# A change to a kernel

A Trainium2 kernel in raw Bass for eight cores. Each change is traced through the code before it is run; then its result is given, and at the end why.

## The inputs

From the reference program:

~~~python
kernel_name = 'mk_adj_resnorm_d1_adj_r2_348090'
_drawn_inputs = setup_inputs
def setup_inputs(seed: int=0):
    np.random.seed(seed)
    _w = jnp.asarray
    def _rec_inputs():
        import jax
        import jax.numpy as jnp
        _gk = jax.random.key(seed)
        x = -9.806e-05 + 1 * jax.random.normal(jax.random.fold_in(_gk, 1), (8192, 128), jnp.float32)
        _w = (1.0 + jnp.arange(8192, dtype=jnp.float32)) ** (-0.5)
        _w = _w / _w.mean()
        _pij = jnp.clip(0.00195312 * _w[:, None] * _w[None, :], 0.0, 1.0)
        _a = jax.random.uniform(jax.random.fold_in(_gk, 2), (8192, 8192)) < _pij
        _a = jnp.logical_or(_a, jnp.eye(8192, dtype=bool))
        _af = _a.astype(jnp.float32)
        adj = _af
        return (x, adj)
    x, adj = _rec_inputs()
    def _L0_gnn_setup():
        import jax, jax.numpy as jnp
        import numpy as np
        N, F_IN, HEADS, F_OUT = (2048, 128, 4, 32)
        DENSITY = 0.05
        key = jax.random.key(seed)
        k_x, k_adj, k_w, k_as, k_ad, k_b = jax.random.split(key, 6)
        x = jax.random.normal(k_x, (N, F_IN), dtype=jnp.float32)
        adj = (jax.random.uniform(k_adj, (N, N)) < DENSITY).astype(jnp.float32)
        adj = jnp.maximum(adj, jnp.eye(N, dtype=jnp.float32))
        weight = jax.random.normal(k_w, (HEADS * F_OUT, F_IN), dtype=jnp.float32) * 0.1
        att_src = jax.random.normal(k_as, (1, HEADS, F_OUT), dtype=jnp.float32) * 0.1
        att_dst = jax.random.normal(k_ad, (1, HEADS, F_OUT), dtype=jnp.float32) * 0.1
        bias = jax.random.normal(k_b, (HEADS * F_OUT,), dtype=jnp.float32) * 0.1
        return {'x': x, 'adj_matrix': adj, 'weight': weight, 'att_src': att_src, 'att_dst': att_dst, 'bias': bias}
    _L0_gnn_all = _L0_gnn_setup()
    _L0_gnn_in = {k: v for k, v in _L0_gnn_all.items() if k in ('weight', 'att_src', 'att_dst', 'bias')}
    del _L0_gnn_all
    return {'x': x, 'adj': adj, 'L0_gnn_weight': _L0_gnn_in['weight'], 'L0_gnn_att_src': _L0_gnn_in['att_src'], 'L0_gnn_att_dst': _L0_gnn_in['att_dst'], 'L0_gnn_bias': _L0_gnn_in['bias']}
def setup_inputs(seed=0):
    import zlib
    import numpy as np
    out = dict(_drawn_inputs(seed))
    spreads = {}
    factors = {}
    for name, (base, spread) in spreads.items():
        noise = np.random.default_rng([zlib.crc32(name.encode()), seed]).standard_normal(out[name].shape)
        drawn = base * np.exp(spread * noise) if base else spread * noise
        out[name] = jnp.asarray(drawn.astype(out[name].dtype))
    for name, factor in factors.items():
        out[name] = (out[name] * factor).astype(out[name].dtype)
    return out
~~~

## The kernel

This version passes the check below.

~~~python
from contextlib import ExitStack
import numpy as np
import concourse.bass as bass
from concourse import mybir
ALU = mybir.AluOpType
ACT = mybir.ActivationFunctionType
AX = mybir.AxisListType
F32 = mybir.dt.float32
F16 = mybir.dt.float16
BF16 = mybir.dt.bfloat16
F8 = mybir.dt.float8e4
P = 128
NCORES = 8
ADJ8 = 1.875
STEEP = 2.0 ** 30
FEATURE_SCALE = 2.0 ** 15
LEAK = 0.2
EPS = 1e-5
TPB = 4
RING = 16
ROUND = 4
CHUNK = 8
PIECE = 8
VALS = 3
EARLY_STEPS = 4
HIGH_LAG = 2
EDGES_LAG = 2
LAST_PART = 2
LAST_BY_TILE = 8
EMPTIED = {3: (0,), 4: (1,), 5: (2,), 6: (3,)}
AFTER_SUMS = (20, 26, 32)
CUT = 2.0 ** -6
GROUPS = ((0, 1), (1, 2), (2, 4), (4, 8))
PE_ORDER = "p0 s0 d0 d1 s1 d2 s2 d3 s3 s4 s5 s6 s7 t p1 b p2 p3 p4 p5 p6 p7".split()
ACT_ORDER = "S p0 d0 d1 c0 d2 c1 d3 c2 c3 E p1 e0 q p2 p3 h0 p4 h1 e1 p5 p6 e2 p7 e3 S".split()
DVE_ORDER = "l0 l1 t0 l2 l3 l4 l5 l6 l7 a c0 b c1 g c2 c3 w0 m0 m1 t1 r1 k0 w1 t2 r2 c4 c5 w2 t3 r3 c6 w3".split()
VECTOR_EARLY = 7
PREPARED = 2
FIRST_HEADS = (2, 2, 2, 2, 1, 1, 2, 2)
ACT_HEADS = ((2, 2, 2, 2, 2, 2, 2, 3), (2, 2, 3))
def gat_resnorm(nc, xT, x_own, adj, w_nat_in, w_t_in, att_src, att_dst, bias, out):
    K, N = xT.shape
    ND = x_own.shape[0]
    HEADS, FO = att_src.shape[1], att_src.shape[2]
    HF = HEADS * FO
    EXT = HF + 2 * HEADS
    NT, DT = N // P, ND // P
    IB, NB = TPB * P, DT // TPB
    NR, NCH, NPIECE = NT // ROUND, NT // CHUNK, 2 * NT // PIECE
    ALL = NB * NT
    V = FO + 1
    HALF = 2 * V
    SPAN = 2 * HALF
    PARTS = 3 * HEADS
    SUMS = PARTS * V
    BANK = 512
    PER_BANK = BANK // EXT
    NH = ND // BANK
    assert K == P and HF == P and ND == CHUNK * P and HEADS == 4 and SUMS <= BANK and 2 * TPB == 8 and IB == BANK
    assert NCH == 8 and HEADS * NT <= 256 and EXT <= 136
    assert RING == NCH * NB and NT % RING == 0 and RING % ROUND == 0
    with ExitStack() as ctx:
        def sb(name, shape, dt=F32):
            return ctx.enter_context(nc.sbuf_tensor(name, shape, dt))
        def sem(name):
            return ctx.enter_context(nc.semaphore(name))
        ps = ctx.enter_context(nc.psum_tensor("ps", [P, 8, BANK], F32))
        feat = sb("feat", [P, NT, HEADS, SPAN], F16)
        adj_f = sb("adj_f", [P, RING, IB])
        masks = sb("masks", [P, RING, IB])
        hs = sb("hs", [P, NT, EXT])
        d_rows = sb("d_rows", [P, HEADS, ND])
        val = sb("val", [P, VALS, PIECE * HF])
        s_all = sb("s_all", [P, NT, HEADS])
        wgt = sb("wgt", [P, 2, NT, HEADS])
        wgt_n = sb("wgt_n", [P, 2, NT, HEADS])
        w_s16 = sb("w_s16", [P, HEADS], BF16)
        w_abs = sb("w_abs", [P, HF + HEADS])
        x_max = sb("x_max", [P, NCH])
        size_w = sb("size_w", [P, HEADS])
        slack_w = sb("slack_w", [P, HEADS])
        ref_s = sb("ref_s", [P, HEADS])
        d_rel = sb("d_rel", [P, DT, HEADS])
        q_own = sb("q_own", [P, DT, HEADS])
        part_max = sb("part_max", [P, HEADS + 1])
        row_max = sb("row_max", [HEADS + 1, 1])
        diag_max = sb("diag_max", [HEADS + 1, HEADS + 1])
        glob = sb("glob", [P, HEADS + 1])
        head_size = sb("head_size", [P, HEADS])
        inv_size = sb("inv_size", [P, HEADS])
        ident = sb("ident", [P, P])
        ones = sb("ones", [P, P])
        head_mask = sb("head_mask", [P, HEADS])
        w_nat = sb("w_nat", [P, K])
        att = sb("att", [P, 2])
        att_cols = sb("att_cols", [P, 8])
        w_ext = sb("w_ext", [P, EXT])
        w_rep = sb("w_rep", [P, HEADS, P])
        xb = sb("xb", [P, DT, HF])
        bias_rows = sb("bias_rows", [P, HF])
        inv_den = sb("inv_den", [P, DT, HEADS])
        stats = sb("stats", [P, DT, 6])
        mean_var = sb("mean_var", [P, DT, 2])
        var_eps = sb("var_eps", [P, DT])
        rstd = sb("rstd", [P, DT])
        minus_half = sb("minus_half", [P, DT])
        x_cols = adj_f[:, :, :].rearrange("p (c r) n -> p c (r n)", c=NCH)
        x16 = adj_f[:, :, :].bitcast(BF16).rearrange("p (c r) (n k) -> p c (r n) k", c=NCH, k=2)[:, :, :, 1]
        h_of = hs[:, :, 0:HF].rearrange("p t (h f) -> p t h f", h=HEADS)
        s_of = hs[:, :, HF:HF + HEADS]
        d_of = hs[:, 0:DT, HF + HEADS:EXT]
        LATE = HEADS * V
        hs_flat = hs[:, :, :].rearrange("p t k -> p (t k)")
        part = lambda n, width: hs_flat[:, n * TPB * LATE:n * TPB * LATE + TPB * width]
        sums = part(0, SUMS).rearrange("p (t q v) -> p t q v", t=TPB, v=V)
        main = part(3, LATE).rearrange("p (t h v) -> p t h v", t=TPB, h=HEADS)
        tail = part(4, LATE).rearrange("p (t h v) -> p t h v", t=TPB, h=HEADS)
        y = part(5, 2 * HF).rearrange("p (b t k) -> p b t k", b=2, t=TPB)
        by_head = sums[:, :, 0:2 * HEADS, :].rearrange("p t (h q) v -> p t h q v", q=2)
        m_f8 = masks[:, :, :].bitcast(F8).rearrange("p r (n h) -> p r n h", h=4)
        a_f8 = adj_f[:, :, :].bitcast(F8).rearrange("p r (n h) -> p r n h", h=4)
        rough = ps[:, 7, 0:HEADS * NT]
        att_psum = ps[:, 7, 0:2 * HEADS]
        w_sums = ps[:, 6, 0:HF + HEADS]
        max_rows = ps[0:HEADS + 1, 6, 0:P]
        max_all = ps[:, 6, P:P + HEADS + 1]
        w_in = sem("w_in")
        att_in = sem("att_in")
        x_in = [sem(f"x_in{c}") for c in range(NCH)]
        own_in = sem("own_in")
        consts = sem("consts")
        w_psum = sem("w_psum")
        w_ready = sem("w_ready")
        att_ready = sem("att_ready")
        rel_ready = sem("rel_ready")
        d_rel_ready = sem("d_rel_ready")
        q_ready = sem("q_ready")
        proj_psum = sem("proj_psum")
        hs_copied = sem("hs_copied")
        d_psum = sem("d_psum")
        d_copied = sem("d_copied")
        x_maxed = sem("x_maxed")
        rough_psum = sem("rough_psum")
        s_ready = sem("s_ready")
        prep = sem("prep")
        max_psum = sem("max_psum")
        exps = sem("exps")
        wgt_ready = sem("wgt_ready")
        val_ready = sem("val_ready")
        high_done = sem("high_done")
        rest_done = sem("rest_done")
        den_done = sem("den_done")
        adj_in = [sem(f"adj_in{r}") for r in range(RING // ROUND)]
        cmp_s = sem("cmp_s")
        cmp_v = sem("cmp_v")
        masks_ready = sem("masks_ready")
        tile_used = sem("tile_used")
        sums_done = sem("sums_done")
        psum_free = sem("psum_free")
        epi = sem("epi")
        xb_ready = sem("xb_ready")
        mv_ready = sem("mv_ready")
        rstd_step = sem("rstd_step")
        norm_done = sem("norm_done")
        stored = sem("stored")
        def group_of(jt):
            return next(g for g, (first, end) in enumerate(GROUPS) if first * CHUNK <= jt < end * CHUNK)
        def act_heads(i):
            if i < len(FIRST_HEADS):
                return FIRST_HEADS[i]
            of_block = ACT_HEADS[i // NT]
            return of_block[i % len(of_block)]
        PARTS_OF = [[slice(0, TPB)]] * (NB - 1) + [[slice(t, t + LAST_PART) for t in range(0, TPB, LAST_PART)]]
        FIRST_PART = [sum(len(p) for p in PARTS_OF[:b]) for b in range(NB)]
        def emptied_after(i):
            if i < NT:
                return ()
            return EMPTIED.get(i % NT, ())
        def piece(n):
            return slice(n // 2 * PIECE, (n // 2 + 1) * PIECE), n % 2, val[:, n % VALS, :].rearrange(
                "p (t h f) -> p t h f", t=PIECE, h=HEADS)
        def columns(tiles, level, kind):
            first = kind * HALF + level * V
            return feat[:, tiles, :, first:first + FO]
        def pieces_at(i):
            if i % (PIECE // 2) or i < EARLY_STEPS:
                return ()
            n = PREPARED + (i - EARLY_STEPS) // (PIECE // 2)
            return (n,) if n < NPIECE else ()
        block = ctx.enter_context(nc.Block())
        @block.sync
        def _(sp):
            sp.dma_start(w_nat[:, :], w_nat_in).then_inc(w_in, 16)
            sp.dma_start(w_ext[:, 0:HF], w_t_in).then_inc(w_in, 16)
            for c in range(NCH):
                sp.dma_start(x_cols[:, c, :], xT[:, c * CHUNK * P:(c + 1) * CHUNK * P]).then_inc(x_in[c], 16)
            def store(b, p):
                tiles = PARTS_OF[b][p]
                first = (b * TPB + tiles.start) * P
                sp.wait_ge(norm_done, FIRST_PART[b] + p + 1)
                sp.dma_start(out[first:first + (tiles.stop - tiles.start) * P, :].rearrange("(t p) k -> p t k", p=P),
                             y[:, b % 2, tiles, :]).then_inc(stored, 16)
            for r in range(NB * NR):
                b, jt = divmod(r * ROUND, NT)
                slot = r * ROUND % RING
                if r < RING // ROUND:
                    sp.wait_ge(proj_psum, (r + 1) * ROUND * NCH // RING)
                    sp.wait_ge(x_maxed, (r + 1) * ROUND * NCH // RING)
                    sp.wait_ge(rough_psum, (r + 1) * ROUND * NCH // RING)
                    if r == 0:
                        sp.wait_ge(d_psum, HEADS * NH)
                else:
                    sp.wait_ge(tile_used, (r + 1) * ROUND - RING)
                sp.dma_start(adj_f[:, slot:slot + ROUND, :],
                             adj[jt * P:(jt + ROUND) * P, b * IB:(b + 1) * IB].rearrange("(j p) n -> p j n", p=P)
                             ).then_inc(adj_in[slot // ROUND], 16)
            for b in range(NB):
                for p in range(len(PARTS_OF[b])):
                    store(b, p)
            sp.wait_ge(stored, 16 * (FIRST_PART[NB - 1] + len(PARTS_OF[NB - 1])))
        @block.gpsimd
        def _(gp):
            gp.memset(ident[:, :], 0.0).then_inc(consts, 1)
            gp.memset(head_mask[:, :], 0.0).then_inc(consts, 1)
            gp.memset(ones[:, :], 1.0).then_inc(consts, 1)
            gp.memset(minus_half[:, :], -0.5).then_inc(consts, 1)
            gp.wait_ge(consts, 4)
            gp.affine_select(out=head_mask[:, :], in_=head_mask[:, :], compare_op=ALU.is_gt, fill=1.0,
                             base=0, pattern=[[FO, HEADS]], channel_multiplier=-1).then_inc(consts, 1)
            gp.affine_select(out=ident[:, :], in_=ident[:, :], compare_op=ALU.not_equal, fill=1.0,
                             base=0, pattern=[[-1, P]], channel_multiplier=1).then_inc(consts, 1)
            gp.wait_ge(consts, 6)
            gp.affine_select(out=head_mask[:, :], in_=head_mask[:, :], compare_op=ALU.is_gt, fill=0.0,
                             base=FO, pattern=[[FO, HEADS]], channel_multiplier=-1).then_inc(consts, 1)
            gp.wait_ge(own_in, 32)
            gp.tensor_tensor(xb[:, :, :], xb[:, :, :],
                             bias_rows[:, :].rearrange("p (a n) -> p a n", a=1).to_broadcast([P, DT, HF]),
                             ALU.add).then_inc(xb_ready, 1)
            for n in range(NPIECE):
                tiles, kind, v = piece(n)
                gp.wait_ge(high_done, n + 1)
                gp.tensor_tensor(columns(tiles, 1, kind), v, columns(tiles, 0, kind), ALU.subtract).then_inc(rest_done, 1)
            for b in range(NB):
                for p, tiles in enumerate(PARTS_OF[b]):
                    k = FIRST_PART[b] + p
                    gp.wait_ge(mv_ready, k + 1)
                    gp.tensor_scalar(var_eps[:, tiles], mean_var[:, tiles, 1], EPS, 1.0, ALU.add, ALU.mult).then_inc(rstd_step, 1)
                    gp.wait_ge(rstd_step, 2 * k + 1)
                    gp.tensor_tensor(rstd[:, tiles], var_eps[:, tiles], minus_half[:, tiles], ALU.pow).then_inc(rstd_step, 1)
        @block.tensor
        def _(pe):
            pe.wait_ge(w_in, 32)
            pe.wait_ge(att_ready, 1)
            pe.matmul(att_psum, w_nat[:, :], att_cols[:, :], start=True, stop=True).then_inc(w_psum, 1)
            pe.wait_ge(w_ready, 3)
            pe.matmul(w_sums, ones[:, :], w_abs[:, :], start=True, stop=True).then_inc(w_psum, 1)
            def rough_terms(c):
                pe.wait_ge(x_in[c], 16)
                if c == 0:
                    pe.wait_ge(w_ready, 4)
                for t in range(CHUNK):
                    place = (c * CHUNK + t) * HEADS
                    mm = pe.matmul(rough[:, place:place + HEADS], x16[:, c, t * P:(t + 1) * P], w_s16[:, :],
                                   start=True, stop=True)
                mm.then_inc(rough_psum, 1)
            def project(c):
                pe.wait_ge(x_in[c], 16)
                if c == 1:
                    pe.wait_ge(d_copied, HEADS * NH)
                if c >= 2:
                    pe.wait_ge(hs_copied, c - 1)
                for t in range(CHUNK):
                    bank, place = 3 * (c % 2) + t // PER_BANK, t % PER_BANK * EXT
                    mm = pe.matmul(ps[:, bank, place:place + EXT], x_cols[:, c, t * P:(t + 1) * P], w_ext[:, :],
                                   start=True, stop=True)
                mm.then_inc(proj_psum, 1)
            def destination_rows(h):
                for half in range(NH):
                    n = h * NH + half
                    if n >= 3:
                        pe.wait_ge(d_copied, n - 2)
                    pe.matmul(ps[:, 3 + n % 3, :], w_rep[:, h, :], x_cols[:, 0, half * BANK:(half + 1) * BANK],
                              start=True, stop=True).then_inc(d_psum, 1)
            def turn_largest(_):
                pe.wait_ge(prep, 2)
                pe.transpose(max_rows, part_max[:, :], ident[:, :]).then_inc(max_psum, 1)
            def spread_largest(_):
                pe.wait_ge(prep, 4)
                pe.matmul(max_all, ones[0:HEADS + 1, :], diag_max[:, :], start=True, stop=True).then_inc(max_psum, 1)
            for what in PE_ORDER:
                {"s": rough_terms, "p": project, "d": destination_rows, "t": turn_largest, "b": spread_largest}[what[0]](
                    int(what[1:] or 0))
            def products(b, jt, t):
                slot, nodes = jt % RING, slice(t * P, (t + 1) * P)
                first, last = jt == 0, jt == NT - 1
                for h in range(3):
                    pe.matmul(ps[:, 2 * t, h * SPAN:(h + 1) * SPAN], m_f8[:, slot, nodes, h], feat[:, jt, h, :],
                              start=first and h == 0, stop=last and h == 2, skip_group_check=True)
                pe.matmul(ps[:, 2 * t + 1, 0:SPAN], m_f8[:, slot, nodes, 3], feat[:, jt, 3, :],
                          start=first, stop=False, skip_group_check=True)
                mm = pe.matmul(ps[:, 2 * t + 1, SPAN:SPAN + HEADS * HALF], a_f8[:, slot, nodes, 3],
                               feat[:, jt, :, HALF:SPAN], start=False, stop=last, skip_group_check=True)
                if last:
                    mm.then_inc(sums_done, 1)
                elif t == TPB - 1:
                    mm.then_inc(tile_used, 1)
            def tile_ready(b, jt):
                if jt % ROUND == 0:
                    pe.wait_ge(masks_ready, b * NR + jt // ROUND + 1)
                if b == 0 and jt % PIECE == 0:
                    pe.wait_ge(rest_done, 2 * (jt // PIECE) + 2)
                    for g, (first, _) in enumerate(GROUPS):
                        if jt == first * CHUNK:
                            pe.wait_ge(den_done, 2 * (g + 1))
            pe.wait_ge(hs_copied, NCH)
            pe.wait_ge(prep, 5)
            for b in range(NB):
                by_tile = LAST_BY_TILE if b == NB - 1 else ROUND
                for t in range(TPB):
                    if b > 0:
                        pe.wait_ge(psum_free, (b - 1) * TPB + t + 1)
                    for jt in range(ROUND):
                        if t == 0:
                            tile_ready(b, jt)
                        products(b, jt, t)
                    if b > 0 and t == 0:
                        pe.wait_ge(sums_done, b * TPB)
                        pe.sem_inc(tile_used, 1)
                for jt in range(ROUND, NT - by_tile):
                    tile_ready(b, jt)
                    for t in range(TPB):
                        products(b, jt, t)
                for t in range(TPB):
                    for jt in range(NT - by_tile, NT):
                        if t == 0:
                            tile_ready(b, jt)
                        products(b, jt, t)
        @block.scalar
        def _(act):
            with nc.allow_non_contiguous_dma(reason="two columns of 128 values"):
                act.dma_start(att[:, 0:1], att_src.rearrange("a h (f o) -> (a h f) o", o=1)).then_inc(att_in, 16)
                act.dma_start(att[:, 1:2], att_dst.rearrange("a h (f o) -> (a h f) o", o=1)).then_inc(att_in, 16)
            def compare(i):
                b, jt = divmod(i, NT)
                if i >= RING:
                    act.wait_ge(tile_used, i - RING + 1)
                if b == 0:
                    act.wait_ge(s_ready, group_of(jt) + 1)
                if i < CHUNK:
                    act.wait_ge(d_copied, act_heads(i) * NH)
                if i == CHUNK:
                    act.wait_ge(d_copied, HEADS * NH)
                for h in range(act_heads(i)):
                    op = act.activation(m_f8[:, i % RING, :, h], d_rows[:, h, b * IB:(b + 1) * IB], ACT.Sigmoid,
                                        bias=s_all[:, jt, h:h + 1], saturate=False)
                op.then_inc(cmp_s, 1)
            def high(n):
                tiles, kind, v = piece(n)
                act.wait_ge(val_ready, n + 1)
                act.activation(columns(tiles, 0, kind), v, ACT.Copy).then_inc(high_done, 1)
            def copy_projected(c):
                act.wait_ge(proj_psum, c + 1)
                for b, first in enumerate(range(0, CHUNK, PER_BANK)):
                    n = min(PER_BANK, CHUNK - first)
                    op = act.activation(hs[:, c * CHUNK + first:c * CHUNK + first + n, :],
                                        ps[:, 3 * (c % 2) + b, 0:n * EXT].rearrange("p (t k) -> p t k", t=n), ACT.Copy)
                op.then_inc(hs_copied, 1)
            def copy_row(h):
                for half in range(NH):
                    n = h * NH + half
                    act.wait_ge(d_psum, n + 1)
                    act.activation(d_rows[:, h, half * BANK:(half + 1) * BANK], ps[:, 3 + n % 3, :],
                                   ACT.Copy).then_inc(d_copied, 1)
            def exponentials(g):
                tiles = slice(GROUPS[g][0] * CHUNK, GROUPS[g][1] * CHUNK)
                act.wait_ge(rel_ready, g + 1)
                act.activation(wgt[:, 0, tiles, :], s_of[:, tiles, :], ACT.Exp, scale=1.0 / STEEP)
                act.activation(wgt[:, 1, tiles, :], s_of[:, tiles, :], ACT.Exp, scale=LEAK / STEEP).then_inc(exps, 1)
            def own_exponentials(_):
                act.wait_ge(d_rel_ready, 1)
                act.activation(q_own[:, :, :], d_rel[:, :, :], ACT.Exp, scale=(1.0 - LEAK) / STEEP).then_inc(q_ready, 1)
            act.dma_start(xb[:, :, :], x_own.rearrange("(t p) k -> p t k", p=P)).then_inc(own_in, 16)
            act.dma_start(bias_rows[:, :], bias.rearrange("(a n) -> a n", a=1).to_broadcast([P, HF])).then_inc(own_in, 16)
            def load_table(func):
                return lambda _: act.preload_act_table(func)
            for what in ACT_ORDER:
                {"S": load_table(ACT.Sigmoid), "E": load_table(ACT.Exp), "p": copy_projected, "d": copy_row,
                 "e": exponentials, "q": own_exponentials, "h": high, "c": compare}[what[0]](int(what[1:] or 0))
            for i in range(EARLY_STEPS, ALL):
                compare(i)
                for n in pieces_at(i - HIGH_LAG):
                    high(n)
        @block.vector
        def _(dve):
            dve.wait_ge(att_in, 32)
            dve.wait_ge(consts, 7)
            dve.tensor_scalar(att_cols[:, 0:HEADS], head_mask[:, :], att[:, 0:1], STEEP, ALU.mult, ALU.mult)
            dve.tensor_scalar(att_cols[:, HEADS:8], head_mask[:, :], att[:, 1:2], STEEP, ALU.mult, ALU.mult).then_inc(att_ready, 1)
            dve.wait_ge(w_psum, 1)
            dve.wait_ge(w_in, 32)
            dve.tensor_copy(w_ext[:, HF:EXT], att_psum).then_inc(w_ready, 1)
            dve.tensor_copy(w_s16[:, :], att_psum[:, 0:HEADS]).then_inc(w_ready, 1)
            dve.wait_ge(w_ready, 1)
            dve.tensor_reduce(w_abs[:, :], w_ext[:, 0:HF + HEADS].rearrange("p (k o) -> p k o", o=1), AX.X, ALU.max,
                              apply_absolute_value=True).then_inc(w_ready, 1)
            dve.tensor_copy(w_rep[:, :, :], att_psum[:, HEADS:8].rearrange("p (h o) -> p h o", o=1)
                            .to_broadcast([P, HEADS, P])).then_inc(w_ready, 1)
            dve.wait_ge(w_psum, 2)
            dve.tensor_reduce(size_w[:, :], w_sums[:, 0:HF].rearrange("p (h f) -> p h f", h=HEADS), AX.X, ALU.max)
            dve.tensor_scalar(slack_w[:, :], w_sums[:, HF:HF + HEADS], CUT, None, ALU.mult).then_inc(w_ready, 1)
            def compare(i):
                b, jt = divmod(i, NT)
                if i >= RING:
                    dve.wait_ge(tile_used, i - RING + 1)
                if b == 0:
                    dve.wait_ge(s_ready, group_of(jt) + 1)
                if i == 0:
                    dve.wait_ge(d_copied, HEADS * NH)
                for h in range(act_heads(i), HEADS):
                    op = dve.tensor_scalar(m_f8[:, i % RING, :, h], d_rows[:, h, b * IB:(b + 1) * IB],
                                           s_all[:, jt, h:h + 1], 0.0, ALU.add, ALU.is_gt, saturate=False)
                op.then_inc(cmp_v, 1)
            def keep_edges(r):
                first = r * ROUND
                slots = slice(first % RING, first % RING + ROUND)
                dve.wait_ge(cmp_v, first + ROUND)
                dve.wait_ge(cmp_s, first + ROUND)
                dve.wait_ge(adj_in[first % RING // ROUND], 16 * (first // RING + 1))
                dve.tensor_tensor(masks[:, slots, :], masks[:, slots, :], adj_f[:, slots, :], ALU.min).then_inc(masks_ready, 1)
            def multiply(n):
                tiles, kind, v = piece(n)
                if n >= VALS:
                    dve.wait_ge(rest_done, n - VALS + 1)
                dve.tensor_tensor(v, h_of[:, tiles, :, :],
                                  wgt_n[:, kind, tiles, :].rearrange("p t (h o) -> p t h o", o=1)
                                  .to_broadcast([P, PIECE, HEADS, FO]), ALU.mult).then_inc(val_ready, 1)
            def terms(g):
                tiles = slice(GROUPS[g][0] * CHUNK, GROUPS[g][1] * CHUNK)
                dve.wait_ge(hs_copied, GROUPS[g][1])
                dve.tensor_copy(s_all[:, tiles, :], s_of[:, tiles, :]).then_inc(s_ready, 1)
            def relative(g):
                n = (GROUPS[g][1] - GROUPS[g][0]) * CHUNK
                tiles = slice(GROUPS[g][0] * CHUNK, GROUPS[g][1] * CHUNK)
                dve.wait_ge(s_ready, g + 1)
                dve.tensor_tensor(s_of[:, tiles, :], s_all[:, tiles, :],
                                  ref_s[:, :].rearrange("p (a h) -> p a h", a=1).to_broadcast([P, n, HEADS]),
                                  ALU.subtract).then_inc(rel_ready, 1)
            def weights(g):
                n = (GROUPS[g][1] - GROUPS[g][0]) * CHUNK
                tiles = slice(GROUPS[g][0] * CHUNK, GROUPS[g][1] * CHUNK)
                last = feat[:, tiles, :, :].rearrange("p t h (k c) -> p k t h c", k=2)
                dve.wait_ge(exps, g + 1)
                for kind in range(2):
                    op = dve.scalar_tensor_tensor(out=wgt_n[:, kind, tiles, :], in0=wgt[:, kind, tiles, :],
                                                  scalar=FEATURE_SCALE,
                                                  in1=inv_size[:, :].rearrange("p (a h) -> p a h", a=1)
                                                  .to_broadcast([P, n, HEADS]), op0=ALU.mult, op1=ALU.mult)
                op.then_inc(wgt_ready, 1)
                for kind in range(2):
                    op = dve.tensor_scalar(last[:, kind, :, :, FO], wgt[:, kind, tiles, :], FEATURE_SCALE, None, ALU.mult)
                op.then_inc(den_done, 1)
                dve.wait_ge(den_done, 2 * g + 1)
                for kind in range(2):
                    op = dve.scalar_tensor_tensor(out=last[:, kind, :, :, V + FO], in0=wgt[:, kind, tiles, :],
                                                  scalar=FEATURE_SCALE, in1=last[:, kind, :, :, FO],
                                                  op0=ALU.mult, op1=ALU.subtract)
                op.then_inc(den_done, 1)
                dve.wait_ge(wgt_ready, g + 1)
            def largest(c):
                dve.wait_ge(x_in[c], 16)
                dve.tensor_reduce(x_max[:, c:c + 1], x_cols[:, c, :], AX.X, ALU.max,
                                  apply_absolute_value=True).then_inc(x_maxed, 1)
            def maxima(_):
                dve.wait_ge(rough_psum, NCH)
                dve.tensor_reduce(part_max[:, 0:HEADS], rough.rearrange("p (t h) -> p h t", h=HEADS), AX.X,
                                  ALU.max).then_inc(prep, 1)
                dve.wait_ge(x_maxed, NCH)
                dve.tensor_reduce(part_max[:, HEADS:HEADS + 1], x_max[:, :], AX.X, ALU.max).then_inc(prep, 1)
            def maxima_of_all(_):
                dve.wait_ge(max_psum, 1)
                dve.tensor_reduce(row_max[:, :], max_rows, AX.X, ALU.max).then_inc(prep, 1)
                dve.wait_ge(prep, 3)
                dve.tensor_scalar(diag_max[:, :], ident[0:HEADS + 1, 0:HEADS + 1], row_max[:, 0:1], None,
                                  ALU.mult).then_inc(prep, 1)
            def references(_):
                dve.wait_ge(max_psum, 2)
                dve.tensor_copy(glob[:, :], max_all).then_inc(prep, 1)
                dve.wait_ge(prep, 5)
                dve.wait_ge(w_ready, 5)
                dve.scalar_tensor_tensor(out=ref_s[:, :], in0=slack_w[:, :], scalar=glob[:, HEADS:HEADS + 1],
                                         in1=glob[:, 0:HEADS], op0=ALU.mult, op1=ALU.add).then_inc(prep, 1)
                dve.tensor_scalar(head_size[:, :], size_w[:, :], glob[:, HEADS:HEADS + 1], 1e-30, ALU.mult,
                                  ALU.max).then_inc(prep, 1)
                dve.wait_ge(prep, 7)
                relative(0)
                dve.reciprocal(inv_size[:, :], head_size[:, :]).then_inc(prep, 1)
                dve.tensor_tensor(d_rel[:, :, :], d_of, ref_s[:, :].rearrange("p (a h) -> p a h", a=1)
                                  .to_broadcast([P, DT, HEADS]), ALU.add).then_inc(d_rel_ready, 1)
                dve.wait_ge(prep, 8)
            for what in DVE_ORDER:
                {"t": terms, "r": relative, "w": weights, "m": multiply, "c": compare, "k": keep_edges,
                 "l": largest, "a": maxima, "b": maxima_of_all, "g": references}[what[0]](int(what[1:] or 0))
            def take_sums(b, t):
                dve.wait_ge(sums_done, b * TPB + t + 1)
                for bank in range(2):
                    q = slice(PARTS // 2 * bank, PARTS // 2 * (bank + 1))
                    op = dve.tensor_reduce(sums[:, t, q, :],
                                           ps[:, 2 * t + bank, 0:SUMS].rearrange("p (q l v) -> p q v l", l=2, v=V),
                                           AX.X, ALU.add)
                op.then_inc(psum_free, 1)
            EPI = 8
            def attention(b, p):
                tiles, k = PARTS_OF[b][p], FIRST_PART[b] + p
                n = tiles.stop - tiles.start
                dve.wait_ge(psum_free, b * TPB + tiles.stop)
                if k == 0:
                    dve.wait_ge(q_ready, 1)
                for t in range(tiles.start, tiles.stop):
                    op = dve.scalar_tensor_tensor(out=tail[:, t, :, :], in0=sums[:, t, 2 * HEADS:PARTS, :],
                                                  scalar=1.0 / ADJ8, in1=by_head[:, t, :, 1, :],
                                                  op0=ALU.mult, op1=ALU.subtract)
                op.then_inc(epi, 1)
                for t in range(tiles.start, tiles.stop):
                    op = dve.tensor_tensor(main[:, t, :, :], by_head[:, t, :, 0, :],
                                           q_own[:, b * TPB + t, :].rearrange("p (h o) -> p h o", o=1)
                                           .to_broadcast([P, HEADS, V]), ALU.mult)
                op.then_inc(epi, 1)
                dve.wait_ge(epi, k * EPI + 2)
                dve.tensor_tensor(main[:, tiles, :, :], main[:, tiles, :, :], tail[:, tiles, :, :],
                                  ALU.add).then_inc(epi, 1)
                dve.wait_ge(epi, k * EPI + 3)
                dve.reciprocal(inv_den[:, tiles, :], main[:, tiles, :, FO]).then_inc(epi, 1)
                dve.wait_ge(epi, k * EPI + 4)
                dve.tensor_tensor(inv_den[:, tiles, :], inv_den[:, tiles, :],
                                  head_size[:, :].rearrange("p (a h) -> p a h", a=1).to_broadcast([P, n, HEADS]),
                                  ALU.mult).then_inc(epi, 1)
                dve.wait_ge(epi, k * EPI + 5)
                dve.tensor_tensor(y[:, b % 2, tiles, :].rearrange("p t (h f) -> p t h f", h=HEADS),
                                  main[:, tiles, :, 0:FO],
                                  inv_den[:, tiles, :].rearrange("p t (h o) -> p t h o", o=1)
                                  .to_broadcast([P, n, HEADS, FO]), ALU.mult).then_inc(epi, 1)
            def residual_stats(b, p):
                tiles, k = PARTS_OF[b][p], FIRST_PART[b] + p
                if k == 0:
                    dve.wait_ge(xb_ready, 1)
                dve.wait_ge(epi, k * EPI + 6)
                own = slice(b * TPB + tiles.start, b * TPB + tiles.stop)
                dve.tensor_tensor(y[:, b % 2, tiles, :], y[:, b % 2, tiles, :], xb[:, own, :], ALU.add).then_inc(epi, 1)
                dve.wait_ge(epi, k * EPI + 7)
                for t in range(tiles.start, tiles.stop):
                    op = dve.bn_stats(stats[:, t, :], y[:, b % 2, t, :])
                op.then_inc(epi, 1)
                dve.wait_ge(epi, k * EPI + 8)
                if b > 0 and p == 0:
                    dve.wait_ge(rstd_step, 2 * k)
                for t in range(tiles.start, tiles.stop):
                    op = dve.bn_aggr(mean_var[:, t, :], stats[:, t, :])
                op.then_inc(mv_ready, 1)
            def normalise(b, p):
                tiles, k = PARTS_OF[b][p], FIRST_PART[b] + p
                dve.wait_ge(rstd_step, 2 * k + 2)
                for t in range(tiles.start, tiles.stop):
                    op = dve.tensor_scalar(y[:, b % 2, t, :], y[:, b % 2, t, :], mean_var[:, t, 0:1], rstd[:, t:t + 1],
                                           ALU.subtract, ALU.mult)
                op.then_inc(norm_done, 1)
            for i in range(EARLY_STEPS, ALL):
                if i >= VECTOR_EARLY:
                    compare(i)
                if i % ROUND == EDGES_LAG - 1 and i >= EARLY_STEPS + ROUND:
                    keep_edges(i // ROUND - 1)
                for n in pieces_at(i):
                    multiply(n)
                for t in emptied_after(i):
                    take_sums(i // NT - 1, t)
                if i // NT > 0:
                    if i % NT == AFTER_SUMS[0]:
                        attention(i // NT - 1, 0)
                    if i % NT == AFTER_SUMS[1]:
                        residual_stats(i // NT - 1, 0)
                    if i % NT == AFTER_SUMS[2]:
                        normalise(i // NT - 1, 0)
            keep_edges(NB * NR - 1)
            b, parts = NB - 1, PARTS_OF[NB - 1]
            for p, tiles in enumerate(parts):
                for t in range(tiles.start, tiles.stop):
                    take_sums(b, t)
                attention(b, p)
                residual_stats(b, p)
            for p in range(len(parts)):
                normalise(b, p)
def kernel(x, adj, L0_gnn_weight, L0_gnn_att_src, L0_gnn_att_dst, L0_gnn_bias):
    import concourse.bacc as bacc
    from concourse.bass_utils import run_bass_kernel_spmd
    x, adj, weight = np.asarray(x), np.asarray(adj), np.asarray(L0_gnn_weight)
    rows = x.shape[0] // NCORES
    shared = {"in_w_nat": weight, "in_w_t": np.ascontiguousarray(weight.T), "in_att_src": np.asarray(L0_gnn_att_src),
              "in_att_dst": np.asarray(L0_gnn_att_dst), "in_bias": np.asarray(L0_gnn_bias)}
    in_maps = []
    for core in range(NCORES):
        own = slice(core * rows, (core + 1) * rows)
        x_c = np.roll(x, -core * rows, axis=0)
        in_maps.append({"in_xT": np.ascontiguousarray(x_c.T), "in_x_own": np.ascontiguousarray(x[own]),
                        "in_adj": np.roll(np.ascontiguousarray(adj[:, own]), -core * rows, axis=0), **shared})
    nc = bacc.Bacc("TRN2", target_bir_lowering=False, num_devices=NCORES)
    names = ["xT", "x_own", "adj", "w_nat", "w_t", "att_src", "att_dst", "bias"]
    args = [nc.dram_tensor("in_" + n, in_maps[0]["in_" + n].shape, mybir.dt.from_np(in_maps[0]["in_" + n].dtype), kind="ExternalInput").ap()
            for n in names]
    out = nc.dram_tensor("out_rows", (rows, x.shape[1]), F32, kind="ExternalOutput").ap()
    gat_resnorm(nc, *args, out)
    r = run_bass_kernel_spmd(nc, in_maps, core_ids=list(range(NCORES)))
    return np.concatenate([r.results[core]["out_rows"] for core in range(NCORES)], axis=0)
~~~

## The check

Each version is built for the chip and then run in the instruction-level simulator with its race detector on. The run must end, and the outputs must be finite and agree with the reference within bounds. A version can fail by a data race, a semaphore race, a deadlock, NaN or inf, wrong values, a read of memory that it has not written, or a refusal by the build. The simulator fills memory that was never written with NaN and refuses most reads of bytes that still belong to an earlier tile.

## Change 1, to the kernel above

~~~diff
--- before.py
+++ after.py
@@ -236,10 +236,21 @@
             gp.tensor_tensor(xb[:, :, :], xb[:, :, :],
                              bias_rows[:, :].rearrange("p (a n) -> p a n", a=1).to_broadcast([P, DT, HF]),
                              ALU.add).then_inc(xb_ready, 1)
+            def multiply(n):
+                tiles, kind, v = piece(n)
+                gp.wait_ge(wgt_ready, group_of(tiles.start) + 1)
+                gp.wait_ge(rest_done, n - VALS + 1)
+                if n == VALS:
+                    gp.wait_ge(val_ready, VALS)
+                gp.tensor_tensor(v, h_of[:, tiles, :, :],
+                                 wgt_n[:, kind, tiles, :].rearrange("p t (h o) -> p t h o", o=1)
+                                 .to_broadcast([P, PIECE, HEADS, FO]), ALU.mult).then_inc(val_ready, 1)
             for n in range(NPIECE):
                 tiles, kind, v = piece(n)
                 gp.wait_ge(high_done, n + 1)
                 gp.tensor_tensor(columns(tiles, 1, kind), v, columns(tiles, 0, kind), ALU.subtract).then_inc(rest_done, 1)
+                if VALS <= n + 2 < NPIECE:
+                    multiply(n + 2)
             for b in range(NB):
                 for p, tiles in enumerate(PARTS_OF[b]):
                     k = FIRST_PART[b] + p
@@ -429,8 +440,6 @@
                 dve.tensor_tensor(masks[:, slots, :], masks[:, slots, :], adj_f[:, slots, :], ALU.min).then_inc(masks_ready, 1)
             def multiply(n):
                 tiles, kind, v = piece(n)
-                if n >= VALS:
-                    dve.wait_ge(rest_done, n - VALS + 1)
                 dve.tensor_tensor(v, h_of[:, tiles, :, :],
                                   wgt_n[:, kind, tiles, :].rearrange("p t (h o) -> p t h o", o=1)
                                   .to_broadcast([P, PIECE, HEADS, FO]), ALU.mult).then_inc(val_ready, 1)
@@ -569,7 +578,8 @@
                 if i % ROUND == EDGES_LAG - 1 and i >= EARLY_STEPS + ROUND:
                     keep_edges(i // ROUND - 1)
                 for n in pieces_at(i):
-                    multiply(n)
+                    if n < VALS:
+                        multiply(n)
                 for t in emptied_after(i):
                     take_sums(i // NT - 1, t)
                 if i // NT > 0:
~~~

### Trace

**Step 1. The hunks.**
- Hunk 1, gpsimd: adds `multiply(n)`, which waits on `wgt_ready`, `rest_done` and (for n == 3) `val_ready`. It reads `hs` through `h_of` and reads `wgt_n`, writes `val`, and increments `val_ready`. It is called for n + 2 after subtraction n, when `VALS <= n + 2 < NPIECE`.
- Hunk 2, vector: drops the wait `rest_done >= n - VALS + 1` from its `multiply`.
- Hunk 3, vector loop: `multiply(n)` runs only for n < VALS.
- No buffer, bank or shape is new.

**Step 2. Is every piece produced exactly once?** NT = 64 and PIECE = 8, so NPIECE = 16. `DVE_ORDER` contains m0 and m1. In the loop, `pieces_at(4)` gives (2,), `pieces_at(8)` gives (3,) and so on up to 15. With the new guard only piece 2 remains there. On gpsimd the condition is `VALS <= n + 2 < NPIECE`: n = 0 gives 2 and is skipped, n = 1 gives 3, n = 7 gives 9, n = 13 gives 15, and n = 14 gives 16 and is skipped. Vector makes 0, 1, 2 and gpsimd makes 3 to 15, so all 16 exist once.

**Step 3. `val_ready` now has two incrementing engines. Can a wait be met by the wrong one?** Vector increments give 1, 2, 3. The first gpsimd increment follows `gp.wait_ge(val_ready, VALS)`, so the count is already 3 when it can happen. It makes 4, and later ones make 5 to 16 from one queue. ACT's `high(n)` waits for n + 1: values 1 to 3 can only come from vector, values 4 and up only from gpsimd. Piece 4 has no such wait, but it sits behind piece 3 on the gpsimd queue; `multiply(4)` also comes after `high_done >= 3`. For `high(3)`, could the increment of piece 4 arrive before that of piece 3? The Trainium skill warns that Q7 cores are not in lockstep across instructions, but each increment needs all eight cores, and each core serves instructions in order. So piece 3 completes first.

**Step 4. Reuse of the `val` ring.** Piece 3 writes slot 0, last read by `high(0)` and by the gpsimd subtraction 0. The gpsimd queue has passed `high_done >= 2`, and `rest_done >= 1` says subtraction 0 is complete. Piece 9 (at n = 7) writes slot 0, last used by piece 6: `high_done >= 8` has passed and the wait is `rest_done >= 7`, meaning subtractions 0 to 6 are done. Piece 15 writes slot 0, used by piece 12: `rest_done >= 13`. The subtraction just issued, n, reads slot n % 3, while the write goes to (n + 2) % 3, a different slot. The old writes by vector to slots 0 to 2 are ordered by `val_ready`, then `high`, then `high_done`.

**Step 5. Gpsimd reads what gpsimd wrote.** Subtraction 3 reads slot 0, written by `multiply(3)` on the same engine. The GPSIMD reference page of the Trainium skill demands a semaphore wait where another core wrote the bytes. Subtraction 3 waits `high_done >= 4`; that increment belongs to `high(3)`, which waited `val_ready >= 4`. The chain covers the completion of the product.

**Step 6. Are `wgt_n` and `hs` written before the gpsimd reads?** Piece 3 covers tiles 8 to 15, `group_of(8)` = 1, so the wait is `wgt_ready >= 2`. `weights(1)` puts the increment on its kind 1 op; kind 0 is ahead in vector's strict FIFO. Piece 4 (tile 16) is group 2, wait 3; piece 8 (tile 32) is group 3, wait 4; piece 15 (tile 56) is group 3, wait 4, which is the last value w3 gives. `h_of` is written by `copy_projected` on ACT. Gpsimd has no `hs_copied` wait of its own. Vector's `terms(g)` waits `hs_copied >= GROUPS[g][1]` and stands before `weights(g)` in `DVE_ORDER`, so `wgt_ready` carries that order. `relative(g)` changes only the `s_of` columns of `hs`, outside 0:HF.

**Step 7. The aliases over `hs`.** `sums`, `main`, `tail` and `y` live in `hs_flat`. Formerly reader and overwriter were both vector. Can `take_sums(0, 0)` at i = 67 now overwrite features that gpsimd is still reading? It waits `sums_done >= 1`. PE gives that after jt = 63 in block 0, and at jt = 56 `tile_ready` waits `rest_done >= 16`. Value 16 needs subtraction 15, which needs `high_done` 16, which needs `val_ready` 16, the increment of `multiply(15)`. Every gpsimd read of `hs` thus precedes the first overwrite. `attention` and `y` come later on vector.

**Step 8. Did the removed vector wait guard anything else?** Piece 2 never took it. Vector's mask writes have `tile_used`, mask merging has `cmp_v`, `cmp_s` and `adj_in`, and the `feat` columns written in `weights` are FO and V + FO of each half, not those of gpsimd. Vector's other users of `val` are gone. Nothing is left exposed.

**Step 9. A cycle?** Gpsimd, after subtraction 1, waits for w1 and piece 2. Vector reaches piece 2 at i = 4 after `DVE_ORDER`, which needs ACT's c0 to c3, h-independent copies and e0 to e3. ACT's h0 and h1 need only m0 and m1, and nothing there waits on gpsimd. ACT runs `high(2)` at i = 6, then `high(3)` at i = 10, which waits `val_ready >= 4` from gpsimd; that needs only subtraction 1 issued, rest 1 and piece 2. `high(n)` generally needs `multiply(n)`, which follows subtraction n - 2, hence `high(n - 2)`: strictly backwards.

For the ring, `compare(16)` waits `tile_used >= 1`, which takes PE jt 0 to 3 with `rest_done >= 2`. `compare(24)` waits for 9, meaning jt = 8 and `rest_done >= 4`, whose `high(3)` ran at i = 10. At the far end `high(15)` falls at i = 58. It is preceded by compare(58), needing `tile_used >= 43`, jt = 42, `rest_done >= 12`, with `high(11)` at i = 42. Always behind. The mask merges for those steps wait on no gpsimd semaphore directly; what they need of gpsimd comes through `tile_used` and through the `high(n)` ahead on ACT's queue. The later `mv_ready` loop starts after piece 15, whose needs come before block 0 ends.

**Step 10. Operand legality and values.** All operands are SBUF float32, so gpsimd's lack of PSUM access does not matter. The patterns are partition plus [8, 4, 32], with a zero last step on the weight, like the 4-D subtraction already on this engine and the `xb` broadcast. `ALU.mult` in fp32 yields the same products. `group_of` and `VALS` are in scope.

**Step 11. Weighing.** No fault was met. The riskiest access is gpsimd reading `h_of` under vector's later overwrite, closed by `pe.wait_ge(rest_done, 2 * (jt // PIECE) + 2)` followed by `sums_done`. Next is the shared `val_ready`, closed by `gp.wait_ge(val_ready, VALS)`. The forecast is a pass.

Verdict before the run: it passes the check (chance of passing: 90 in 100).

### Result

The version passed the check. It also gave the right result on a Trainium2 chip.

## Why change 1 passed

A near version failed with a data race:

~~~text
RaceCondition: Single-core race (core 0)
WRITE(val) without proper synchronization with prior op READ(val) which is Activation instruction #60, but this WRITE is only synchronized with Activation instructions through #55.
Prior Instruction I-3132 : ACT Activation wait:S[val_ready]>=3 out=[dt.float16@feat_set+4224:[[33792, 128], [132, 32], [1, 32]]] in=[dt.float32@val_set+2048:[[3072, 128], [1, 1024]], 0, 1, 0] func=ActivationFunctionType.Copy  update:S[high_done]++1
[cut]
~~~

From that version to this one:

~~~diff
--- before.py
+++ after.py
@@ -241,4 +241,6 @@
                 gp.wait_ge(wgt_ready, group_of(tiles.start) + 1)
                 gp.wait_ge(rest_done, n - VALS + 1)
+                if n == VALS:
+                    gp.wait_ge(val_ready, VALS)
                 gp.tensor_tensor(v, h_of[:, tiles, :, :],
                                  wgt_n[:, kind, tiles, :].rearrange("p t (h o) -> p t h o", o=1)
~~~

The riskiest place is `val_ready`, which vector and gpsimd now both increment. Vector makes pieces 0, 1 and 2; gpsimd makes 3 to 15. Without the added wait, piece 3, which follows subtraction 1 on the gpsimd queue, itself waits only for `wgt_ready >= 2` and `rest_done >= 1`. Vector still has `t2 r2 c4 c5 w2 t3 r3 c6 w3` between w1 and piece 2 at i = 4. Piece 3 can therefore finish first.

The near version lacks `if n == VALS:` / `gp.wait_ge(val_ready, VALS)`. Its message names an Activation with `wait:S[val_ready]>=3` that reads `val_set+2048`. With 1024 elements per slot that is slot 2, so the instruction is `high(2)`; its output offset 4224 = 8 x 528 is tile 8. The printed part of the message does not name the writer, but only vector's `multiply(2)` is left: every gpsimd write to slot 2 follows a subtraction that waited `high_done >= 3`. The numbers agree: between the last exponential of `e3`, which vector awaited in `w3`, and `high(2)`, ACT issues four comparison activations (one in `compare(4)`, one in `compare(5)`, two in `compare(6)`), so `high(2)` is the fifth after it, as #60 is after #55. Gpsimd's increment can supply the third count, so `high(2)` may read slot 2 before piece 2 is written.

With the wait, counts 1 to 3 come from vector alone and 4 to 16 from gpsimd in order. The rule comes from the code and the message: a count proves a particular write only if no other engine's increment can stand in for it. Slot reuse is held by `high_done` and `rest_done`.

The trace in hindsight. The forecast was right. Step 3 decided it: it split the counts into 1 to 3 from vector and 4 upwards from gpsimd, which is exactly what the added wait secures and what the near version loses. Step 4 closed slot reuse and step 7 closed the overwrite of `hs` by the sums. Recounted: `compare(58)` waits for 43, `jt = 42` needs `rest_done >= 12`, and `high(11)` falls at i = 42, as step 9 says. No step rested on left-out lines. The run settles the doubts about a cycle and operand legality for this build, and the chip gave the right result too.

To carry over. When part of a producer loop moves to a second engine that increments the same semaphore, check that the new engine's first increment cannot occur before the old engine's last one, and that each consumer's count still identifies one particular write.
